# A change to a kernel

A Trainium2 kernel in raw Bass. Each change is traced through the code before it is run; then its result is given, and at the end why.

## The inputs

The reference program's inputs, by name, type and shape:

~~~text
L0_attn_x: float32 [8, 256, 128]
L0_attn_Wq: float32 [8, 128, 128]
L0_attn_bq: float32 [8, 128]
L0_attn_Wk: float32 [8, 128, 128]
L0_attn_bk: float32 [8, 128]
L0_attn_Wv: float32 [8, 128, 128]
L0_attn_bv: float32 [8, 128]
L0_attn_Wo: float32 [8, 128, 128]
L0_attn_bo: float32 [8, 128]
L0_attn_ln1_s: float32 [8, 128]
L0_attn_ln1_b: float32 [8, 128]
L0_attn_Wf1: float32 [8, 128, 512]
L0_attn_bf1: float32 [8, 512]
L0_attn_Wf2: float32 [8, 512, 128]
L0_attn_bf2: float32 [8, 128]
L0_attn_ln2_s: float32 [8, 128]
L0_attn_ln2_b: float32 [8, 128]
L0_ffn_router_w: float32 [128, 8]
L0_ffn_gate_w: float32 [8, 128, 128]
L0_ffn_up_w: float32 [8, 128, 128]
L0_ffn_down_w: float32 [8, 128, 128]
L0_ffn_shared_gate_w: float32 [128, 256]
L0_ffn_shared_up_w: float32 [128, 256]
L0_ffn_shared_down_w: float32 [256, 128]
L0_c: float32 [8, 128]
L0_wmod: float32 [128, 768]
~~~

## The kernel

This version passes the check below. Parts that the changes do not touch are left out, as marked.

~~~python
import math
from contextlib import ExitStack
import concourse.bass as bass
from concourse import mybir
ALU = mybir.AluOpType
ACT = mybir.ActivationFunctionType
F32 = mybir.dt.float32
F32R = mybir.dt.float32r
BF16 = mybir.dt.bfloat16
AX_X = mybir.AxisListType.X
P = 128
NB, L, D = 8, 256, 128
LAYERS, F = 8, 512
E = 8
G = 512
CH = NB * L // G
HB = G // L
T = G // P
FJ = F // P
NI = LAYERS * CH
SHARED = 2
U = SHARED + E
FIRST = 2
EPS_LN, EPS_Z, EPS_MOD = 1e-6, 1e-6, 1e-5
LN_SET = "natural_log_exp_and_others"
def adaln_block(nc, x, w_qkv, w_o, w_f1, w_f2, v_a, v_bo, v_ln1, v_bf1, v_bf2, v_ln2, c_t, w_mod,
                w_router, w_unit, ident_in, select_in, lower_in, out):
    with ExitStack() as ctx:
        def sb(name, shape, dt=F32):
            return ctx.enter_context(nc.sbuf_tensor(name, shape, dt))
        def sem(name):
            return ctx.enter_context(nc.semaphore(name))
        ident = sb("ident", [P, P])
        wqkv = sb("wqkv", [P, 3 * P])
        wo = sb("wo", [P, P])
        wf1 = sb("wf1", [P, F])
        wf2 = sb("wf2", [P, FJ, P])
        va = sb("va", [P, 3])
        vbo = sb("vbo", [P, 1])
# ... lines 40 to 42 left out
        vln2 = sb("vln2", [P, 2])
        x0 = sb("x0", [P, CH, T, D])
        xs = [sb(f"xs{c}", [P, G]) for c in range(CH)]
        x2 = [sb(f"x2_{c}", [P, G]) for c in range(CH)]
        vt = [sb(f"vt{c}", [P, G]) for c in range(CH)]
        ek, eq = sb("ek", [P, G]), sb("eq", [P, G])
        mk, mq = sb("mk", [P, G]), sb("mq", [P, G])
        kk, qk, kv_full = sb("kk", [P, G]), sb("qk", [P, G]), sb("kv_full", [P, G])
        lden, dd = sb("lden", [P, G]), sb("dd", [P, G])
        bk1, elu_q_sb, kpos = sb("bk1", [P, 1]), sb("elu_q_sb", [P, G]), sb("kpos", [P, HB])
        ksum, kvsum, rk = sb("ksum", [P, HB]), sb("kvsum", [P, HB]), sb("rk", [P, HB])
        nck = sb("nck", [P, HB])
        g1, y1, g2, y2 = sb("g1", [P, G]), sb("y1", [P, G]), sb("g2", [P, G]), sb("y2", [P, G])
# ... lines 56 to 63 left out
        c_eps, c_lneps, c_half = sb("c_eps", [P, 1]), sb("c_lneps", [P, 1]), sb("c_half", [P, T])
# ... lines 65 to 71 left out
        wr = sb("wr", [P, E])
        wu = sb("wu", [P, U, 3, P])
        wu_hi, wu_lo = sb("wu_hi", [P, U, 3, P], F32R), sb("wu_lo", [P, U, 3, P], F32R)
        h_hi = [sb(f"h_hi{i}", [P, G], F32R) for i in range(2)]
        h_lo = [sb(f"h_lo{i}", [P, G], F32R) for i in range(2)]
        sel32, sel = sb("sel32", [3 * E, E * P]), sb("sel", [P, E * P], F32R)
        lower = sb("lower", [P, E * E])
        zf = sb("zf", [P, G])
# ... lines 80 to 84 left out
        rank, comb, comb2 = sb("rank", [P, T, E]), sb("comb", [P, T, E]), sb("comb2", [P, T, E])
        cs = sb("cs", [P, T, 2, E])
        cst = [sb(f"cst{i}", [P, G], F32R) for i in range(2)]
        sg = [sb(f"sg{i}", [P, G]) for i in range(2)]
        su = [sb(f"su{i}", [P, G]) for i in range(2)]
        sc = [sb(f"sc{i}", [P, G]) for i in range(3)]
        sc_hi = [sb(f"sc_hi{i}", [P, G], F32R) for i in range(2)]
        sc_lo = [sb(f"sc_lo{i}", [P, G], F32R) for i in range(2)]
        yf = sb("yf", [P, G])
        ot = [sb(f"ot{i}", [P, T, D]) for i in range(2)]
        bank = [ctx.enter_context(nc.psum_tensor(f"bank{i}", [P, G], F32)) for i in range(8)]
        ps_k, ps_q, ps_v, ps_f0, ps_f1, ps_b, ps_d, ps_y = bank
        ps_ff = [ps_f0, ps_f1, ps_y, ps_k]
        gate_bank, up_bank = [ps_k, ps_f1], [ps_b, ps_f0]
        def gates(i):
            return gate_bank[i % 2] if i else ps_v
        ld = {k: sem(f"ld_{k}") for k in ("const", "mod", "moe", "wqkv", "va", "wo", "vbo", "vln1",
                                          "wf1", "vbf1", "wf2", "vbf2", "vln2")}
        ld["x0"] = [sem(f"ld_x0_{c}") for c in range(CH)]
        consts_set, padded = sem("consts_set"), sem("padded")
        silu_c, mod_mm, mod_copied, mod_done = sem("silu_c"), sem("mod_mm"), sem("mod_copied"), sem("mod_done")
        ga_parts = sem("ga_parts")
        k_mm, q_mm, v_mm = sem("k_mm"), sem("q_mm"), sem("v_mm")
        ek_ready, eq_ready = sem("ek_ready"), sem("eq_ready")
        bk1_ready, elu_q, kpos_ready = sem("bk1_ready"), sem("elu_q"), sem("kpos_ready")
        mk_ready, k_ready, mq_ready, q_ready = sem("mk_ready"), sem("k_ready"), sem("mq_ready"), sem("q_ready")
        rk_ready, kv_ready, nck_ready = sem("rk_ready"), sem("kv_ready"), sem("nck_ready")
        lden_ready, dd_ready, v_ready = sem("lden_ready"), sem("dd_ready"), sem("v_ready")
        wo_mm, g1_ready, y1_ready = sem("wo_mm"), sem("g1_ready"), sem("y1_ready")
        ff1_mm, h_ready, ff2_mm, g2_ready, y2_ready = (sem("ff1_mm"), sem("h_ready"), sem("ff2_mm"),
                                                       sem("g2_ready"), sem("y2_ready"))
        x2_ready, x_ready = sem("x2_ready"), sem("x_ready")
        to_tm = {k: sem(f"to_tm{k}") for k in "BDF"}
        bn_done = {k: sem(f"bn_done{k}") for k in "IBDF"}
        agg_done = {k: sem(f"agg_done{k}") for k in "IBDF"}
        var_ready = {k: sem(f"var_ready{k}") for k in "IBDF"}
# ... lines 121 to 136 left out
        out_rows = out.rearrange("(c h p j) d -> p c h j d", c=CH, h=HB, p=P)
        def buf(k, n):
            return f"F{n % 2}" if k == "F" else f"I{n}" if k == "I" else k
        def rows_of(k, n):
            return hf[n][:].rearrange("p (t d) -> p t d", t=T) if k == "I" else xh[k][:]
        def half(ap, h):
            return ap[:, h * L:(h + 1) * L]
        def has(n):
            return not isinstance(n, int) or 0 <= n < NI
        def wait(eng, s, value):
            if not isinstance(value, int) or value > 0:
                eng.wait_ge(s, value)
        def routed(i):
            return i // U * E + max(i % U - SHARED, 0)
        def run(extra, place):
            if extra and place in extra:
                extra[place]()
        def splits(i):
            return min(max(i - FIRST, 0), CH * U - FIRST - 2)
        def unit_done(eng, i):
            if i % U >= SHARED:
                eng.wait_ge(sc_ready, routed(i) + 1)
            else:
                eng.wait_ge(su_ready, i + 1)
        def slots(eng, one_slot, extra=None):
            one_slot(0, 0, 0, extra)
            for s in range(1, CH - 1):
                one_slot(s, s % CH, s // CH)
            with eng.Fori(0, LAYERS - 1) as i:
                for j in range(CH):
                    s = CH - 1 + j
                    one_slot(i * CH + s, s % CH, i + s // CH)
            one_slot(NI - 1, CH - 1, LAYERS - 1)
        block = ctx.enter_context(nc.Block())
        @block.sync
        def _(sp):
            for c in range(CH):
                x0_rows = x0[:, c, :, :].rearrange("p (h j) d -> p h j d", h=HB)
                sp.dma_start(x0_rows, x_rows[:, c]).then_inc(ld["x0"][c], 16)
                if c == 0:
                    sp.dma_start(ident[:], ident_in).then_inc(ld["const"], 16)
            def layer_loads(l, first):
                if not first:
                    sp.wait_ge(v_mm, CH * l)
                    sp.dma_start(wqkv[:], w_qkv[l]).then_inc(ld["wqkv"], 16)
                    sp.wait_ge(kv_ready, CH * l)
                    sp.wait_ge(elu_q, CH * l)
                    sp.wait_ge(bk1_ready, l)
                    sp.dma_start(va[:], v_a[l]).then_inc(ld["va"], 16)
                if not first:
                    sp.wait_ge(wo_mm, CH * l)
                sp.dma_start(wo[:], w_o[l]).then_inc(ld["wo"], 16)
                if not first:
                    sp.wait_ge(g1_ready, CH * l)
                sp.dma_start(vbo[:], v_bo[l]).then_inc(ld["vbo"], 16)
                if not first:
                    sp.wait_ge(x2_ready, HB * CH * l)
                sp.dma_start(vln1[:], v_ln1[l]).then_inc(ld["vln1"], 16)
                if not first:
                    sp.wait_ge(ff1_mm, FJ * CH * l)
                sp.dma_start(wf1[:], w_f1[l]).then_inc(ld["wf1"], 16)
                if not first:
                    sp.wait_ge(h_ready, FJ * CH * l)
                sp.dma_start(vbf1[:], v_bf1[l]).then_inc(ld["vbf1"], 16)
                if not first:
                    sp.wait_ge(ff2_mm, CH * l)
                sp.dma_start(wf2[:], w_f2[l]).then_inc(ld["wf2"], 16)
                if not first:
                    sp.wait_ge(g2_ready, CH * l)
                sp.dma_start(vbf2[:], v_bf2[l]).then_inc(ld["vbf2"], 16)
                if not first:
                    sp.wait_ge(x_ready, CH * l + CH)
                sp.dma_start(vln2[:], v_ln2[l]).then_inc(ld["vln2"], 16)
            layer_loads(0, True)
            sp.dma_start(wr[:], w_router).then_inc(ld["moe"], 16)
            sp.dma_start(sel32[:], select_in).then_inc(ld["moe"], 16)
            sp.dma_start(lower[:], lower_in).then_inc(ld["moe"], 16)
            for u in range(U):
                sp.dma_start(wu[:, u], w_unit[:, u]).then_inc(ld["moe"], 16)
            with sp.Fori(1, LAYERS) as l:
                layer_loads(l, False)
            for c in range(CH):
                sp.wait_ge(ot_ready, c + 1)
                ot_rows = ot[c % 2][:, :, :].rearrange("p (h j) d -> p h j d", h=HB)
                sp.dma_start(out_rows[:, c], ot_rows).then_inc(stored[c % 2], 16)
            for i in range(2):
                sp.wait_ge(stored[i], 16 * CH // 2)
        MOE_LOADS = 16 * (3 + U)
        ORDER = list(range(FIRST, U)) + list(range(FIRST))
        @block.tensor
        def _(pe):
            def transposes(out_bank, src, done):
                for j in range(T):
                    t = src[:, j, :] if len(src.shape) == 3 else src[:, j * P:(j + 1) * P]
                    mm = nc.tensor.transpose(out_bank[:, j * P:(j + 1) * P], t, ident[:])
                mm.then_inc(done, 1)
# ... lines 233 to 239 left out
            def keep_awake(n, out_bank):
                for _ in range(n):
                    nc.tensor.transpose(out_bank[:, 0:P], ident[:], ident[:])
            def first_to_fm(c):
                pe.wait_ge(normed["I"], c + 1)
                transposes([ps_f0, ps_f1, ps_b, ps_d][c], rows_of("I", c), to_fm["I"])
            def rest_to_fm():
                for c in range(1, CH):
                    first_to_fm(c)
            first_to_fm(0)
            def slot(s, c, l, extra=None):
                a, b, f, d = s, s - 1, s - 2, s - 3
                if has(a):
                    pe.wait_ge(x_ready, a + 1)
                    if c == 0:
                        pe.wait_ge(ld["wqkv"], 4 * a + 16)
                    if has(a - 3):
                        pe.wait_ge(h_ready, 4 * (a - 3) + 4)
                    elif has(a - 1):
                        pe.wait_ge(k_ready, a)
                    nc.tensor.matmul(ps_k[:], wqkv[:, 0:P], xs[c][:], start=True, stop=True).then_inc(k_mm, 1)
                    if has(a - 1):
                        pe.wait_ge(elu_q, a)
                    nc.tensor.matmul(ps_q[:], wqkv[:, P:2 * P], xs[c][:], start=True, stop=True).then_inc(q_mm, 1)
                    if has(a - 1):
                        pe.wait_ge(kv_ready, a)
                    nc.tensor.matmul(half(ps_v, 0), wqkv[:, 2 * P:3 * P], half(xs[c], 0), start=True, stop=True)
                if has(f):
                    pe.wait_ge(normed["B"], f + 1)
                    transposes(ps_b, xh["B"], to_fm["B"])
                if has(a):
                    nc.tensor.matmul(half(ps_v, 1), wqkv[:, 2 * P:3 * P], half(xs[c], 1),
                                     start=True, stop=True).then_inc(v_mm, 1)
                run(extra, "start")
                def last_norm_to_tm():
                    pe.wait_ge(y2_ready, d + 1)
                    pe.wait_ge(x_ready, d + CH)
                    transposes(ps_d, y2, to_tm["D"])
                if has(d) and has(b):
                    last_norm_to_tm()
                def ff1(j):
                    if j == 0:
                        wait(pe, g2_ready, f)
                        if isinstance(f, int) and f == 0:
                            pe.wait_ge(mod_copied, 1)
                        if (c - 2) % CH == 0:
                            pe.wait_ge(ld["wf1"], 4 * f + 16)
                    if j == 3:
                        pe.wait_ge(k_ready, a + 1 if has(a) else NI)
                        if not has(a):
                            pe.wait_ge(h_ready, 4 * f)
                    if j == 0:
                        for h in range(HB):
                            pe.wait_ge(x2_ready, HB * f + h + 1)
                            mm = nc.tensor.matmul(half(ps_ff[0], h), wf1[:, 0:P], half(x2[(c - 2) % CH], h),
                                                  start=True, stop=True)
                    else:
                        mm = nc.tensor.matmul(ps_ff[j][:], wf1[:, j * P:(j + 1) * P], x2[(c - 2) % CH][:],
                                              start=True, stop=True)
                    mm.then_inc(ff1_mm, 1)
                def ff2(j):
                    if j == 0 and (c - 2) % CH == 0:
                        pe.wait_ge(ld["wf2"], 4 * f + 16)
                    pe.wait_ge(h_ready, 4 * f + j + 1)
                    mm = nc.tensor.matmul(ps_f0[:], wf2[:, j, :], hid[:, j, :], start=(j == 0), stop=(j == FJ - 1))
                    if j == FJ - 1:
                        mm.then_inc(ff2_mm, 1)
                if has(f):
                    ff1(0)
                    ff1(1)
                    ff1(2)
                    if not has(a):
                        ff1(3)
                if has(b):
                    pe.wait_ge(v_ready, b + 1)
                    if (c - 1) % CH == 0:
                        pe.wait_ge(ld["wo"], 4 * b + 16)
                    wait(pe, x2_ready, HB * b)
                    if isinstance(b, int) and b == 0:
                        pe.wait_ge(x_ready, CH)
                    nc.tensor.matmul(ps_b[:], wo[:], vt[(c - 1) % CH][:], start=True, stop=True).then_inc(wo_mm, 1)
                if has(d) and not has(b):
                    last_norm_to_tm()
                run(extra, "before ff2")
                if has(f):
                    ff2(0)
                    if has(a):
                        ff1(3)
                run(extra, "middle")
                if has(f):
                    ff2(1)
                if has(b):
                    pe.wait_ge(y1_ready, b + 1)
                    transposes(ps_b, y1, to_tm["B"])
                if has(d):
                    pe.wait_ge(normed["D"], d + 1)
                    transposes(ps_d, xh["D"], to_fm["D"])
                if has(f):
                    ff2(2)
                    ff2(3)
            slots(pe, slot, {"middle": rest_to_fm})
            last = NI - 1
# ... lines 342 to 383 left out
            def last_to_fm():
                pe.wait_ge(normed["D"], NI)
                transposes(ps_v, xh["D"], to_fm["D"])
# ... lines 387 to 455 left out
            def scores_0():
                pe.wait_ge(ld["moe"], MOE_LOADS)
                scores(0)
            def unit_0():
                gate(0)
                up(0)
# ... lines 462 to 496 left out
        def _(act):
# ... lines 498 to 504 left out
            def first_norm(c):
                act.wait_ge(to_fm["I"], c + 1)
                for h in range(HB):
                    b = c * HB + h
                    ev = nc.scalar.activation(half(xs[c], h), half([ps_f0, ps_f1, ps_b, ps_d][c], h), ACT.Identity,
                                              bias=mod[:, 0, b:b + 1], scale=m1[:, 0, b:b + 1])
                ev.then_inc(x_ready, 1)
            def rest_of_first_norm():
                for c in range(1, CH):
                    first_norm(c)
            first_norm(0)
            act.wait_ge(consts_set, 4)
            def slot(s, c, l, extra=None):
                a, b, f, d = s, s - 1, s - 2, s - 3
                if has(d):
                    act.wait_ge(ff2_mm, d + 1)
                    if (c - 3) % CH == 0:
                        act.wait_ge(ld["vbf2"], 4 * d + 16)
                    nc.scalar.activation(g2[:], ps_f0[:], ACT.Gelu_apprx_tanh, bias=vbf2[:, 0:1]).then_inc(g2_ready, 1)
                run(extra, "start")
                if (has(a) or has(b)) and not (isinstance(s, int) and s == 1):
                    nc.scalar.preload_act_table_set(LN_SET)
                if has(b):
                    act.wait_ge(q_ready, b + 1)
                    nc.scalar.activation(lden[:], qk[:], ACT.Ln, bias=c_eps[:, 0:1]).then_inc(lden_ready, 1)
                    act.wait_ge(lden_ready, b + 1)
                    nc.scalar.activation(dd[:], lden[:], ACT.Exp, bias=c_lneps[:, 0:1], scale=-1.0).then_inc(dd_ready, 1)
                if has(a):
                    act.wait_ge(k_mm, a + 1)
                    if c == 0:
                        act.wait_ge(ld["va"], 4 * a + 16)
                    nc.scalar.activation(ek[:], ps_k[:], ACT.Exp, bias=va[:, 0:1]).then_inc(ek_ready, 1)
                    act.wait_ge(q_mm, a + 1)
                    nc.scalar.activation(eq[:], ps_q[:], ACT.Exp, bias=va[:, 1:2]).then_inc(eq_ready, 1)
                for j in range(FJ):
                    if has(f):
                        act.wait_ge(ff1_mm, 4 * f + j + 1)
                        if j == 0 and (c - 2) % CH == 0:
                            act.wait_ge(ld["vbf1"], 4 * f + 16)
                        nc.scalar.activation(hid[:, j, :], ps_ff[j][:], ACT.Gelu_apprx_tanh,
                                             bias=vbf1[:, j:j + 1]).then_inc(h_ready, 1)
                    if j == 0:
                        run(extra, "after the first gelu")
                    if j == 0 and has(b):
                        act.wait_ge(wo_mm, b + 1)
                        if (c - 1) % CH == 0:
                            act.wait_ge(ld["vbo"], 4 * b + 16)
                        nc.scalar.activation(g1[:], ps_b[:], ACT.Gelu_apprx_tanh, bias=vbo[:, 0:1]).then_inc(g1_ready, 1)
                    if j == 1:
                        run(extra, "middle")
                    if j == 3:
                        run(extra, "before the last norm")
                    if j == 3 and has(d):
                        act.wait_ge(to_fm["D"], d + 1)
                        if (c - 3) % CH == 0:
                            act.wait_ge(ld["vln2"], 4 * d + 16)
                        nc.scalar.activation(xs[(c - 3) % CH][:], ps_d[:], ACT.Identity,
                                             bias=vln2[:, 1:2], scale=vln2[:, 0:1]).then_inc(x_ready, 1)
                run(extra, "end")
            slots(act, slot, {"middle": rest_of_first_norm})
            act.wait_ge(ld["moe"], MOE_LOADS)
            def second_norm(c):
                act.wait_ge(to_fm["F"], c + 1)
                for h in range(HB):
                    b = c * HB + h
                    ev = nc.scalar.activation(half(hf[c], h), half(ps_v, h), ACT.Identity,
                                              bias=mod[:, 3, b:b + 1], scale=m1[:, 1, b:b + 1])
                ev.then_inc(hf_ready, 1)
# ... lines 573 to 647 left out
        def _(pool):
# ... lines 649 to 653 left out
            nc.gpsimd.memset(c_lneps[:], math.log(EPS_Z)).then_inc(consts_set, 1)
            nc.gpsimd.memset(c_tiny[:], 1e-30).then_inc(consts_set, 1)
            pool.wait_ge(consts_set, 4)
            def rstd(k, n):
                pool.wait_ge(var_ready[k], n + 1)
                nc.gpsimd.tensor_tensor(rs[buf(k, n)][:], ve[buf(k, n)][:], c_half[:], ALU.pow).then_inc(rstd_ready[k], 1)
            for c in range(CH):
                rstd("I", c)
            def slot(s, c, l, extra=None):
                a, b, d = s, s - 1, s - 3
                if has(d):
                    pool.wait_ge(g2_ready, d + 1)
                    nc.gpsimd.tensor_tensor(y2[:], g2[:], x2[(c - 3) % CH][:], ALU.add).then_inc(y2_ready, 1)
                    rstd("D", d)
                if has(b):
                    pool.wait_ge(g1_ready, b + 1)
                    nc.gpsimd.tensor_tensor(y1[:], g1[:], xs[(c - 1) % CH][:], ALU.add).then_inc(y1_ready, 1)
                if has(a):
                    pool.wait_ge(elu_q, a + 1)
                    pool.wait_ge(k_ready, a + 1)
                    nc.gpsimd.tensor_tensor(kpos[:], ksum[:], c_tiny[:], ALU.add).then_inc(kpos_ready, 1)
                    for h in range(HB):
                        qh = nc.gpsimd.tensor_scalar(half(qk, h), half(elu_q_sb, h), 1.0, ksum[:, h:h + 1],
                                                     ALU.add, ALU.mult)
                    qh.then_inc(q_ready, 1)
                run(extra, "end")
                if has(b):
                    rstd("B", b)
            def split_weights_lo(us):
                for u in us:
                    pool.wait_ge(wu_hi_ready, ORDER.index(u) + 1)
                    nc.gpsimd.tensor_tensor(wu_lo[:, u, :, :], wu[:, u, :, :], wu_hi[:, u, :, :].bitcast(F32),
                                            ALU.subtract).then_inc(wu_lo_ready, 1)
            slots(pool, slot)
            slot(NI, 0, LAYERS, {"end": lambda: rstd("F", 0)})
            split_weights_lo(ORDER[:2])
            slot(NI + 1, 1, LAYERS)
            split_weights_lo(ORDER[2:4])
            pool.wait_ge(g2_ready, NI)
            nc.gpsimd.tensor_tensor(y2[:], g2[:], x2[CH - 1][:], ALU.add).then_inc(y2_ready, 1)
            def split_h(c):
                if c >= 2:
# ... lines 696 to 701 left out
            for i in range(FIRST, CH * U - 2):
# ... lines 703 to 713 left out
                if k >= 2:
                    pool.wait_ge(down_mm, i - 1)
                nc.gpsimd.tensor_tensor(sc_lo[k % 2][:], sc[i % 3][:], sc_hi[k % 2][:].bitcast(F32),
                                        ALU.subtract).then_inc(sc_lo_ready, 1)
                if k + 6 < U:
                    split_weights_lo(ORDER[k + 6:k + 7])
        @block.vector
        def _(dve):
            def stats(k, n, src, eps):
                q = buf(k, n)
                for j in range(T):
                    bn = nc.vector.bn_stats(st[q][:, j, :], src[:, j, :])
                bn.then_inc(bn_done[k], 1)
                dve.wait_ge(bn_done[k], n + 1)
                s_even, s_odd = st[q][:, :, 1:3], st[q][:, :, 4:6]
                nc.vector.tensor_tensor(dif[q][:], s_even[:, :, 0], s_odd[:, :, 0], ALU.subtract)
                nc.vector.scalar_tensor_tensor(out=sq[q][:], in0=s_even[:, :, 1], scalar=D * eps, in1=s_odd[:, :, 1],
                                               op0=ALU.add, op1=ALU.add).then_inc(agg_done[k], 1)
                dve.wait_ge(agg_done[k], 3 * n + 1)
                nc.vector.scalar_tensor_tensor(out=dif2[q][:], in0=dif[q][:], scalar=0.25, in1=dif[q][:],
                                               op0=ALU.mult, op1=ALU.mult).then_inc(agg_done[k], 1)
                dve.wait_ge(agg_done[k], 3 * n + 2)
                nc.vector.scalar_tensor_tensor(out=ve[q][:], in0=sq[q][:], scalar=1.0 / D, in1=dif2[q][:],
                                               op0=ALU.mult, op1=ALU.add).then_inc(var_ready[k], 1)
                nc.vector.scalar_tensor_tensor(out=mean[q][:], in0=dif[q][:], scalar=-0.5, in1=s_even[:, :, 0],
                                               op0=ALU.mult, op1=ALU.add).then_inc(agg_done[k], 1)
            def normalize(k, n, src):
                q = buf(k, n)
                dve.wait_ge(agg_done[k], 3 * n + 3)
                dve.wait_ge(rstd_ready[k], n + 1)
                for j in range(T):
                    ap = nc.vector.tensor_scalar(rows_of(k, n)[:, j, :], src[:, j, :], mean[q][:, j:j + 1], rs[q][:, j:j + 1],
                                                 ALU.subtract, ALU.mult)
                ap.then_inc(normed[k], 1)
            def tiles(ps):
                return ps[:].rearrange("p (t d) -> p t d", t=T)
# ... lines 750 to 771 left out
            def slot(s, c, l, extra=None):
                a, b, f, d = s, s - 1, s - 2, s - 3
                if has(f):
# ... lines 775 to 777 left out
                    for h in range(HB):
                        nc.vector.tensor_scalar(half(x2[(c - 2) % CH], h), half(ps_b, h), vln1[:, 0:1], vln1[:, 1:2],
                                                ALU.mult, ALU.add).then_inc(x2_ready, 1)
                if has(b):
                    dve.wait_ge(nck_ready, b + 1)
                    dve.wait_ge(dd_ready, b + 1)
                    for h in range(HB):
                        vv = nc.vector.tensor_scalar(half(vt[(c - 1) % CH], h), half(dd, h), 1.0,
                                                     nck[:, h:h + 1], ALU.subtract, ALU.mult)
                    vv.then_inc(v_ready, 1)
                run(extra, "before the last norm")
                if has(d):
                    dve.wait_ge(to_tm["D"], d + 1)
                    stats("D", d, tiles(ps_d), EPS_LN)
                if has(a):
                    if c == 0:
                        dve.wait_ge(ld["va"], 16 * l + 16)
                        nc.vector.tensor_scalar(bk1[:], va[:, 0:1], 1.0, None, ALU.add).then_inc(bk1_ready, 1)
                    dve.wait_ge(ek_ready, a + 1)
                    nc.vector.tensor_scalar(mk[:], ek[:], 1.0, None, ALU.min).then_inc(mk_ready, 1)
                    if c == 0:
                        dve.wait_ge(bk1_ready, l + 1)
                    dve.wait_ge(eq_ready, a + 1)
                    nc.vector.tensor_scalar(mq[:], eq[:], 1.0, -1.0, ALU.min, ALU.add).then_inc(mq_ready, 1)
                    dve.wait_ge(mk_ready, a + 1)
                    for h in range(HB):
                        kh = nc.vector.scalar_tensor_tensor(out=half(kk, h), in0=half(ps_k, h), scalar=bk1[:, 0:1],
                                                            in1=half(mk, h), op0=ALU.add, op1=ALU.max,
                                                            accum_out=ksum[:, h:h + 1])
                    kh.then_inc(k_ready, 1)
                run(extra, "within the last norm")
                if has(d):
                    normalize("D", d, tiles(ps_d))
                run(extra, "after the last norm")
                if has(a):
                    dve.wait_ge(mq_ready, a + 1)
                    nc.vector.scalar_tensor_tensor(out=elu_q_sb[:], in0=ps_q[:], scalar=va[:, 1:2], in1=mq[:],
                                                   op0=ALU.add, op1=ALU.max).then_inc(elu_q, 1)
# ... lines 816 to 818 left out
                if has(a):
                    dve.wait_ge(k_ready, a + 1)
                    dve.wait_ge(v_mm, a + 1)
                    for h in range(HB):
                        kv = nc.vector.scalar_tensor_tensor(out=half(kv_full, h), in0=half(ps_v, h), scalar=va[:, 2:3],
                                                            in1=half(kk, h), op0=ALU.add, op1=ALU.mult,
                                                            accum_out=kvsum[:, h:h + 1])
                    kv.then_inc(kv_ready, 1)
                    dve.wait_ge(kpos_ready, a + 1)
                    nc.vector.reciprocal(rk[:], kpos[:]).then_inc(rk_ready, 1)
                run(extra, "within the first norm")
                if has(b):
                    normalize("B", b, tiles(ps_b))
                if has(a):
                    dve.wait_ge(kv_ready, a + 1)
                    dve.wait_ge(rk_ready, a + 1)
                    nc.vector.scalar_tensor_tensor(out=nck[:], in0=kvsum[:], scalar=-1.0, in1=rk[:],
                                                   op0=ALU.mult, op1=ALU.mult).then_inc(nck_ready, 1)
            slots(dve, slot)
            STEPS = 9
            def step(n, op):
                op.then_inc(rt, 1)
                dve.wait_ge(rt, n)
            def residual(c):
                dve.wait_ge(to_tm["F"], c + 1)
                nc.vector.tensor_tensor(x0[:, c], tiles(ps_q), x0[:, c], ALU.add).then_inc(x_new, 1)
            def residual_stats(c):
                dve.wait_ge(x_new, c + 1)
                stats("F", c, x0[:, c], EPS_MOD)
            def second_norm(c):
                if c:
                    dve.wait_ge(to_fm["F"], c)
                normalize("F", c, x0[:, c])
# ... lines 852 to 854 left out
            def v4(t):
                return t[:].rearrange("p t (a b) -> p t a b", a=E)
# ... lines 857 to 922 left out
                    stats("D", NI - 1, tiles(ps_v), EPS_LN)
                if i == U + 3:
                    normalize("D", NI - 1, tiles(ps_v))
# ... lines 926 to 943 left out
def kernel(**inputs):
# ... lines 945 to 947 left out
    def w(name):
        return np.asarray(inputs[name])
    def stack(*names):
        return np.ascontiguousarray(np.stack([w(n) for n in names], axis=-1))
# ... lines 952 to 955 left out
    sg = w("L0_ffn_shared_gate_w").reshape(D, 2, P)
    su = w("L0_ffn_shared_up_w").reshape(D, 2, P)
# ... lines 958 to 983 left out
    args = [nc.dram_tensor(k, a.shape, mybir.dt.from_np(a.dtype), kind="ExternalInput").ap() for k, a in arrays.items()]
    result = nc.dram_tensor("out_0", (NB * L, D), F32, kind="ExternalOutput").ap()
# ... lines 986 to 989 left out
~~~

## The check

Each version is built for the chip and then run in the instruction-level simulator with its race detector on. The run must end, and the outputs must be finite and agree with the reference within bounds. A version can fail by a data race, a semaphore race, a deadlock, NaN or inf, wrong values, a read of memory that it has not written, or a refusal by the build. The simulator fills memory that was never written with NaN and refuses most reads of bytes that still belong to an earlier tile. The race detector takes semaphore waits and drains, with what follows from them, as order. Queue order serves between TensorE's matmuls and transposes, except in the row-tile case below; on another engine it does not order a compute instruction's write after an earlier compute instruction's read, whatever the distance. It also counts as data races, when nothing orders them, two engines on one PSUM bank and 32-partition quadrant, reads included; two matmuls from different row tiles of one tiling mode into one bank and quadrant; and two Pool instructions in which different Q7 cores both read or both write the same 16 partitions, the cores being counted from each operand's start partition. A wait on an engine's compute instruction covers its earlier compute instructions. Most reads of SBUF or PSUM bytes last written under another tensor's name are refused, padding included.

## Change 1, to the kernel above

~~~diff
--- before.py
+++ after.py
@@ -32,6 +32,7 @@
             return ctx.enter_context(nc.semaphore(name))
         ident = sb("ident", [P, P])
         wqkv = sb("wqkv", [P, 3 * P])
+        wqkv_hi, wqkv_lo = sb("wqkv_hi", [P, 3 * P], F32R), sb("wqkv_lo", [P, 3 * P], F32R)
         wo = sb("wo", [P, P])
         wf1 = sb("wf1", [P, F])
         wf2 = sb("wf2", [P, FJ, P])
@@ -43,6 +44,8 @@
         vln2 = sb("vln2", [P, 2])
         x0 = sb("x0", [P, CH, T, D])
         xs = [sb(f"xs{c}", [P, G]) for c in range(CH)]
+        xs_hi = [sb(f"xs_hi{c}", [P, G], F32R) for c in range(CH)]
+        xs_lo = [sb(f"xs_lo{c}", [P, G], F32R) for c in range(CH)]
         x2 = [sb(f"x2_{c}", [P, G]) for c in range(CH)]
         vt = [sb(f"vt{c}", [P, G]) for c in range(CH)]
         ek, eq = sb("ek", [P, G]), sb("eq", [P, G])
@@ -72,8 +75,7 @@
         wr = sb("wr", [P, E])
         wu = sb("wu", [P, U, 3, P])
         wu_hi, wu_lo = sb("wu_hi", [P, U, 3, P], F32R), sb("wu_lo", [P, U, 3, P], F32R)
-        h_hi = [sb(f"h_hi{i}", [P, G], F32R) for i in range(2)]
-        h_lo = [sb(f"h_lo{i}", [P, G], F32R) for i in range(2)]
+        h_hi, h_lo = xs_hi[:2], xs_lo[:2]
         sel32, sel = sb("sel32", [3 * E, E * P]), sb("sel", [P, E * P], F32R)
         lower = sb("lower", [P, E * E])
         zf = sb("zf", [P, G])
@@ -85,11 +87,9 @@
         rank, comb, comb2 = sb("rank", [P, T, E]), sb("comb", [P, T, E]), sb("comb2", [P, T, E])
         cs = sb("cs", [P, T, 2, E])
         cst = [sb(f"cst{i}", [P, G], F32R) for i in range(2)]
-        sg = [sb(f"sg{i}", [P, G]) for i in range(2)]
-        su = [sb(f"su{i}", [P, G]) for i in range(2)]
+        sg, su = [ek, eq], [mk, mq]
         sc = [sb(f"sc{i}", [P, G]) for i in range(3)]
-        sc_hi = [sb(f"sc_hi{i}", [P, G], F32R) for i in range(2)]
-        sc_lo = [sb(f"sc_lo{i}", [P, G], F32R) for i in range(2)]
+        sc_hi, sc_lo = xs_hi[2:], xs_lo[2:]
         yf = sb("yf", [P, G])
         ot = [sb(f"ot{i}", [P, T, D]) for i in range(2)]
         bank = [ctx.enter_context(nc.psum_tensor(f"bank{i}", [P, G], F32)) for i in range(8)]
@@ -114,6 +114,8 @@
         ff1_mm, h_ready, ff2_mm, g2_ready, y2_ready = (sem("ff1_mm"), sem("h_ready"), sem("ff2_mm"),
                                                        sem("g2_ready"), sem("y2_ready"))
         x2_ready, x_ready = sem("x2_ready"), sem("x_ready")
+        x_hi_ready, x_lo_ready = sem("x_hi_ready"), sem("x_lo_ready")
+        wq_hi_ready, wq_lo_ready = sem("wq_hi_ready"), sem("wq_lo_ready")
         to_tm = {k: sem(f"to_tm{k}") for k in "BDF"}
         bn_done = {k: sem(f"bn_done{k}") for k in "IBDF"}
         agg_done = {k: sem(f"agg_done{k}") for k in "IBDF"}
@@ -141,6 +143,10 @@
             return hf[n][:].rearrange("p (t d) -> p t d", t=T) if k == "I" else xh[k][:]
         def half(ap, h):
             return ap[:, h * L:(h + 1) * L]
+        def plain(a):
+            return isinstance(a, int) and a < CH - 1
+        def splits_next(s, c):
+            return c == CH - 1 and not (isinstance(s, int) and s == NI - 1)
         def has(n):
             return not isinstance(n, int) or 0 <= n < NI
         def wait(eng, s, value):
@@ -158,10 +164,10 @@
                 eng.wait_ge(sc_ready, routed(i) + 1)
             else:
                 eng.wait_ge(su_ready, i + 1)
-        def slots(eng, one_slot, extra=None):
-            one_slot(0, 0, 0, extra)
-            for s in range(1, CH - 1):
-                one_slot(s, s % CH, s // CH)
+        def slots(eng, one_slot, *extras):
+            extras = extras + (None,) * (CH - 1 - len(extras))
+            for s in range(CH - 1):
+                one_slot(s, s % CH, s // CH, extras[s])
             with eng.Fori(0, LAYERS - 1) as i:
                 for j in range(CH):
                     s = CH - 1 + j
@@ -177,7 +183,8 @@
                     sp.dma_start(ident[:], ident_in).then_inc(ld["const"], 16)
             def layer_loads(l, first):
                 if not first:
-                    sp.wait_ge(v_mm, CH * l)
+                    sp.wait_ge(v_mm, CH * l - 1)
+                    sp.wait_ge(wq_lo_ready, l)
                     sp.dma_start(wqkv[:], w_qkv[l]).then_inc(ld["wqkv"], 16)
                     sp.wait_ge(kv_ready, CH * l)
                     sp.wait_ge(elu_q, CH * l)
@@ -205,7 +212,7 @@
                     sp.wait_ge(g2_ready, CH * l)
                 sp.dma_start(vbf2[:], v_bf2[l]).then_inc(ld["vbf2"], 16)
                 if not first:
-                    sp.wait_ge(x_ready, CH * l + CH)
+                    sp.wait_ge(x_hi_ready, CH * l + 1)
                 sp.dma_start(vln2[:], v_ln2[l]).then_inc(ld["vln2"], 16)
             layer_loads(0, True)
             sp.dma_start(wr[:], w_router).then_inc(ld["moe"], 16)
@@ -249,49 +256,75 @@
             first_to_fm(0)
             def slot(s, c, l, extra=None):
                 a, b, f, d = s, s - 1, s - 2, s - 3
+                third = {"k": 0, "v": 2 * P, "q": P}
+                def qkv_high(key, bank):
+                    w = slice(third[key], third[key] + P)
+                    if plain(a):
+                        return nc.tensor.matmul(bank[:], wqkv[:, w], xs[c][:], start=True, stop=True)
+                    nc.tensor.matmul(bank[:], wqkv_hi[:, w], xs_hi[c][:], start=True, stop=False)
+                    return nc.tensor.matmul(bank[:], wqkv_lo[:, w], xs_hi[c][:], start=False, stop=False)
+                def qkv_low(key, bank):
+                    w = slice(third[key], third[key] + P)
+                    return nc.tensor.matmul(bank[:], wqkv_hi[:, w], xs_lo[c][:], start=False, stop=True)
                 if has(a):
                     pe.wait_ge(x_ready, a + 1)
-                    if c == 0:
-                        pe.wait_ge(ld["wqkv"], 4 * a + 16)
+                    if plain(a):
+                        pe.wait_ge(ld["wqkv"], 16)
+                    else:
+                        pe.wait_ge(x_hi_ready, a - CH + 2)
+                    if not plain(a) and (c == 0 or c == CH - 1):
+                        pe.wait_ge(wq_hi_ready, l + 1)
+                        pe.wait_ge(wq_lo_ready, l + 1)
                     if has(a - 3):
                         pe.wait_ge(h_ready, 4 * (a - 3) + 4)
                     elif has(a - 1):
                         pe.wait_ge(k_ready, a)
-                    nc.tensor.matmul(ps_k[:], wqkv[:, 0:P], xs[c][:], start=True, stop=True).then_inc(k_mm, 1)
+                    km = qkv_high("k", ps_k)
+                    if plain(a):
+                        km.then_inc(k_mm, 1)
+                    if has(a - 1):
+                        pe.wait_ge(kv_ready, a)
+                    vm = qkv_high("v", ps_v)
+                    if plain(a):
+                        vm.then_inc(v_mm, 1)
                     if has(a - 1):
                         pe.wait_ge(elu_q, a)
-                    nc.tensor.matmul(ps_q[:], wqkv[:, P:2 * P], xs[c][:], start=True, stop=True).then_inc(q_mm, 1)
-                    if has(a - 1):
-                        pe.wait_ge(kv_ready, a)
-                    nc.tensor.matmul(half(ps_v, 0), wqkv[:, 2 * P:3 * P], half(xs[c], 0), start=True, stop=True)
+                    qm = qkv_high("q", ps_q)
+                    if plain(a):
+                        qm.then_inc(q_mm, 1)
                 if has(f):
                     pe.wait_ge(normed["B"], f + 1)
                     transposes(ps_b, xh["B"], to_fm["B"])
-                if has(a):
-                    nc.tensor.matmul(half(ps_v, 1), wqkv[:, 2 * P:3 * P], half(xs[c], 1),
-                                     start=True, stop=True).then_inc(v_mm, 1)
+                if has(a) and not plain(a):
+                    pe.wait_ge(x_lo_ready, a - CH + 2)
+                    qkv_low("k", ps_k).then_inc(k_mm, 1)
+                    qkv_low("q", ps_q).then_inc(q_mm, 1)
                 run(extra, "start")
                 def last_norm_to_tm():
                     pe.wait_ge(y2_ready, d + 1)
                     pe.wait_ge(x_ready, d + CH)
+                    if has(d + CH - 1) and not (isinstance(d, int) and d == 0):
+                        pe.wait_ge(x_hi_ready, d + 1)
                     transposes(ps_d, y2, to_tm["D"])
                 if has(d) and has(b):
                     last_norm_to_tm()
+                if has(a) and not plain(a):
+                    qkv_low("v", ps_v).then_inc(v_mm, 1)
                 def ff1(j):
+                    if j == 2 and (c - 2) % CH == 0:
+                        pe.wait_ge(ld["wf1"], 4 * f + 16)
+                    if j == 2 and isinstance(f, int) and f == 0:
+                        pe.wait_ge(mod_copied, 1)
                     if j == 0:
                         wait(pe, g2_ready, f)
-                        if isinstance(f, int) and f == 0:
-                            pe.wait_ge(mod_copied, 1)
-                        if (c - 2) % CH == 0:
-                            pe.wait_ge(ld["wf1"], 4 * f + 16)
                     if j == 3:
                         pe.wait_ge(k_ready, a + 1 if has(a) else NI)
                         if not has(a):
                             pe.wait_ge(h_ready, 4 * f)
-                    if j == 0:
+                    if j == 2:
                         for h in range(HB):
                             pe.wait_ge(x2_ready, HB * f + h + 1)
-                            mm = nc.tensor.matmul(half(ps_ff[0], h), wf1[:, 0:P], half(x2[(c - 2) % CH], h),
+                            mm = nc.tensor.matmul(half(ps_ff[2], h), wf1[:, 2 * P:3 * P], half(x2[(c - 2) % CH], h),
                                                   start=True, stop=True)
                     else:
                         mm = nc.tensor.matmul(ps_ff[j][:], wf1[:, j * P:(j + 1) * P], x2[(c - 2) % CH][:],
@@ -305,11 +338,8 @@
                     if j == FJ - 1:
                         mm.then_inc(ff2_mm, 1)
                 if has(f):
+                    ff1(2)
                     ff1(0)
-                    ff1(1)
-                    ff1(2)
-                    if not has(a):
-                        ff1(3)
                 if has(b):
                     pe.wait_ge(v_ready, b + 1)
                     if (c - 1) % CH == 0:
@@ -320,14 +350,13 @@
                     nc.tensor.matmul(ps_b[:], wo[:], vt[(c - 1) % CH][:], start=True, stop=True).then_inc(wo_mm, 1)
                 if has(d) and not has(b):
                     last_norm_to_tm()
+                if has(f):
+                    ff1(1)
+                    ff1(3)
                 run(extra, "before ff2")
                 if has(f):
                     ff2(0)
-                    if has(a):
-                        ff1(3)
                 run(extra, "middle")
-                if has(f):
-                    ff2(1)
                 if has(b):
                     pe.wait_ge(y1_ready, b + 1)
                     transposes(ps_b, y1, to_tm["B"])
@@ -335,6 +364,7 @@
                     pe.wait_ge(normed["D"], d + 1)
                     transposes(ps_d, xh["D"], to_fm["D"])
                 if has(f):
+                    ff2(1)
                     ff2(2)
                     ff2(3)
             slots(pe, slot, {"middle": rest_to_fm})
@@ -512,6 +542,13 @@
             def rest_of_first_norm():
                 for c in range(1, CH):
                     first_norm(c)
+            def split_qkv_hi(l):
+                act.wait_ge(ld["wqkv"], 16 * l + 16)
+                wait(act, v_mm, CH * l)
+                nc.scalar.activation(wqkv_hi[:], wqkv[:], ACT.Copy).then_inc(wq_hi_ready, 1)
+            def first_high():
+                act.wait_ge(x_ready, CH)
+                nc.scalar.activation(xs_hi[CH - 1][:], xs[CH - 1][:], ACT.Copy).then_inc(x_hi_ready, 1)
             first_norm(0)
             act.wait_ge(consts_set, 4)
             def slot(s, c, l, extra=None):
@@ -527,41 +564,50 @@
                 if has(b):
                     act.wait_ge(q_ready, b + 1)
                     nc.scalar.activation(lden[:], qk[:], ACT.Ln, bias=c_eps[:, 0:1]).then_inc(lden_ready, 1)
-                    act.wait_ge(lden_ready, b + 1)
-                    nc.scalar.activation(dd[:], lden[:], ACT.Exp, bias=c_lneps[:, 0:1], scale=-1.0).then_inc(dd_ready, 1)
                 if has(a):
                     act.wait_ge(k_mm, a + 1)
                     if c == 0:
                         act.wait_ge(ld["va"], 4 * a + 16)
                     nc.scalar.activation(ek[:], ps_k[:], ACT.Exp, bias=va[:, 0:1]).then_inc(ek_ready, 1)
+                if has(b):
+                    act.wait_ge(lden_ready, b + 1)
+                    nc.scalar.activation(dd[:], lden[:], ACT.Exp, bias=c_lneps[:, 0:1], scale=-1.0).then_inc(dd_ready, 1)
+                if has(a):
                     act.wait_ge(q_mm, a + 1)
                     nc.scalar.activation(eq[:], ps_q[:], ACT.Exp, bias=va[:, 1:2]).then_inc(eq_ready, 1)
+                if has(b):
+                    act.wait_ge(wo_mm, b + 1)
+                    if (c - 1) % CH == 0:
+                        act.wait_ge(ld["vbo"], 4 * b + 16)
+                    nc.scalar.activation(g1[:], ps_b[:], ACT.Gelu_apprx_tanh, bias=vbo[:, 0:1]).then_inc(g1_ready, 1)
                 for j in range(FJ):
                     if has(f):
-                        act.wait_ge(ff1_mm, 4 * f + j + 1)
+                        act.wait_ge(ff1_mm, 4 * f + (2, 3, 1, 4)[j])
                         if j == 0 and (c - 2) % CH == 0:
                             act.wait_ge(ld["vbf1"], 4 * f + 16)
                         nc.scalar.activation(hid[:, j, :], ps_ff[j][:], ACT.Gelu_apprx_tanh,
                                              bias=vbf1[:, j:j + 1]).then_inc(h_ready, 1)
                     if j == 0:
                         run(extra, "after the first gelu")
-                    if j == 0 and has(b):
-                        act.wait_ge(wo_mm, b + 1)
-                        if (c - 1) % CH == 0:
-                            act.wait_ge(ld["vbo"], 4 * b + 16)
-                        nc.scalar.activation(g1[:], ps_b[:], ACT.Gelu_apprx_tanh, bias=vbo[:, 0:1]).then_inc(g1_ready, 1)
                     if j == 1:
                         run(extra, "middle")
                     if j == 3:
                         run(extra, "before the last norm")
+                    if j == 3 and has(a) and splits_next(s, c):
+                        split_qkv_hi(l + 1)
                     if j == 3 and has(d):
                         act.wait_ge(to_fm["D"], d + 1)
                         if (c - 3) % CH == 0:
                             act.wait_ge(ld["vln2"], 4 * d + 16)
                         nc.scalar.activation(xs[(c - 3) % CH][:], ps_d[:], ACT.Identity,
                                              bias=vln2[:, 1:2], scale=vln2[:, 0:1]).then_inc(x_ready, 1)
+                        if has(s + 1):
+                            act.wait_ge(v_mm, d + 1)
+                            nc.scalar.activation(xs_hi[(c - 3) % CH][:], ps_d[:], ACT.Identity,
+                                                 bias=vln2[:, 1:2], scale=vln2[:, 0:1]).then_inc(x_hi_ready, 1)
                 run(extra, "end")
-            slots(act, slot, {"middle": rest_of_first_norm})
+            slots(act, slot, {"middle": rest_of_first_norm}, None,
+                  {"before the last norm": lambda: (split_qkv_hi(0), first_high())})
             act.wait_ge(ld["moe"], MOE_LOADS)
             def second_norm(c):
                 act.wait_ge(to_fm["F"], c + 1)
@@ -659,6 +705,10 @@
                 nc.gpsimd.tensor_tensor(rs[buf(k, n)][:], ve[buf(k, n)][:], c_half[:], ALU.pow).then_inc(rstd_ready[k], 1)
             for c in range(CH):
                 rstd("I", c)
+            def split_x_lo(c, n):
+                pool.wait_ge(x_ready, n + CH)
+                pool.wait_ge(x_hi_ready, n + 1)
+                nc.gpsimd.tensor_tensor(xs_lo[c][:], xs[c][:], xs_hi[c][:].bitcast(F32), ALU.subtract).then_inc(x_lo_ready, 1)
             def slot(s, c, l, extra=None):
                 a, b, d = s, s - 1, s - 3
                 if has(d):
@@ -679,12 +729,16 @@
                 run(extra, "end")
                 if has(b):
                     rstd("B", b)
+                if has(d) and has(s + 1):
+                    pool.wait_ge(v_mm, d + 1)
+                    split_x_lo((c - 3) % CH, d + 1)
+                run(extra, "last")
             def split_weights_lo(us):
                 for u in us:
                     pool.wait_ge(wu_hi_ready, ORDER.index(u) + 1)
                     nc.gpsimd.tensor_tensor(wu_lo[:, u, :, :], wu[:, u, :, :], wu_hi[:, u, :, :].bitcast(F32),
                                             ALU.subtract).then_inc(wu_lo_ready, 1)
-            slots(pool, slot)
+            slots(pool, slot, None, None, {"last": lambda: split_x_lo(CH - 1, 0)})
             slot(NI, 0, LAYERS, {"end": lambda: rstd("F", 0)})
             split_weights_lo(ORDER[:2])
             slot(NI + 1, 1, LAYERS)
@@ -719,11 +773,13 @@
                     split_weights_lo(ORDER[k + 6:k + 7])
         @block.vector
         def _(dve):
-            def stats(k, n, src, eps):
+            def stats_of_rows(k, n, src):
                 q = buf(k, n)
                 for j in range(T):
                     bn = nc.vector.bn_stats(st[q][:, j, :], src[:, j, :])
                 bn.then_inc(bn_done[k], 1)
+            def variance(k, n, eps):
+                q = buf(k, n)
                 dve.wait_ge(bn_done[k], n + 1)
                 s_even, s_odd = st[q][:, :, 1:3], st[q][:, :, 4:6]
                 nc.vector.tensor_tensor(dif[q][:], s_even[:, :, 0], s_odd[:, :, 0], ALU.subtract)
@@ -737,6 +793,9 @@
                                                op0=ALU.mult, op1=ALU.add).then_inc(var_ready[k], 1)
                 nc.vector.scalar_tensor_tensor(out=mean[q][:], in0=dif[q][:], scalar=-0.5, in1=s_even[:, :, 0],
                                                op0=ALU.mult, op1=ALU.add).then_inc(agg_done[k], 1)
+            def stats(k, n, src, eps):
+                stats_of_rows(k, n, src)
+                variance(k, n, eps)
             def normalize(k, n, src):
                 q = buf(k, n)
                 dve.wait_ge(agg_done[k], 3 * n + 3)
@@ -779,32 +838,40 @@
                         nc.vector.tensor_scalar(half(x2[(c - 2) % CH], h), half(ps_b, h), vln1[:, 0:1], vln1[:, 1:2],
                                                 ALU.mult, ALU.add).then_inc(x2_ready, 1)
                 if has(b):
+                    dve.wait_ge(kv_ready, b + 1)
+                    dve.wait_ge(rk_ready, b + 1)
+                    nc.vector.scalar_tensor_tensor(out=nck[:], in0=kvsum[:], scalar=-1.0, in1=rk[:],
+                                                   op0=ALU.mult, op1=ALU.mult).then_inc(nck_ready, 1)
+                run(extra, "before the last norm")
+                if has(d):
+                    dve.wait_ge(to_tm["D"], d + 1)
+                    stats_of_rows("D", d, tiles(ps_d))
+                if has(b):
                     dve.wait_ge(nck_ready, b + 1)
                     dve.wait_ge(dd_ready, b + 1)
                     for h in range(HB):
                         vv = nc.vector.tensor_scalar(half(vt[(c - 1) % CH], h), half(dd, h), 1.0,
                                                      nck[:, h:h + 1], ALU.subtract, ALU.mult)
                     vv.then_inc(v_ready, 1)
-                run(extra, "before the last norm")
-                if has(d):
-                    dve.wait_ge(to_tm["D"], d + 1)
-                    stats("D", d, tiles(ps_d), EPS_LN)
                 if has(a):
                     if c == 0:
                         dve.wait_ge(ld["va"], 16 * l + 16)
                         nc.vector.tensor_scalar(bk1[:], va[:, 0:1], 1.0, None, ALU.add).then_inc(bk1_ready, 1)
                     dve.wait_ge(ek_ready, a + 1)
                     nc.vector.tensor_scalar(mk[:], ek[:], 1.0, None, ALU.min).then_inc(mk_ready, 1)
+                if has(d):
+                    variance("D", d, EPS_LN)
+                if has(a):
                     if c == 0:
                         dve.wait_ge(bk1_ready, l + 1)
-                    dve.wait_ge(eq_ready, a + 1)
-                    nc.vector.tensor_scalar(mq[:], eq[:], 1.0, -1.0, ALU.min, ALU.add).then_inc(mq_ready, 1)
                     dve.wait_ge(mk_ready, a + 1)
                     for h in range(HB):
                         kh = nc.vector.scalar_tensor_tensor(out=half(kk, h), in0=half(ps_k, h), scalar=bk1[:, 0:1],
                                                             in1=half(mk, h), op0=ALU.add, op1=ALU.max,
                                                             accum_out=ksum[:, h:h + 1])
                     kh.then_inc(k_ready, 1)
+                    dve.wait_ge(eq_ready, a + 1)
+                    nc.vector.tensor_scalar(mq[:], eq[:], 1.0, -1.0, ALU.min, ALU.add).then_inc(mq_ready, 1)
                 run(extra, "within the last norm")
                 if has(d):
                     normalize("D", d, tiles(ps_d))
@@ -824,17 +891,18 @@
                                                             in1=half(kk, h), op0=ALU.add, op1=ALU.mult,
                                                             accum_out=kvsum[:, h:h + 1])
                     kv.then_inc(kv_ready, 1)
-                    dve.wait_ge(kpos_ready, a + 1)
-                    nc.vector.reciprocal(rk[:], kpos[:]).then_inc(rk_ready, 1)
+                    if splits_next(s, c):
+                        split_qkv_lo(l + 1)
                 run(extra, "within the first norm")
                 if has(b):
                     normalize("B", b, tiles(ps_b))
                 if has(a):
-                    dve.wait_ge(kv_ready, a + 1)
-                    dve.wait_ge(rk_ready, a + 1)
-                    nc.vector.scalar_tensor_tensor(out=nck[:], in0=kvsum[:], scalar=-1.0, in1=rk[:],
-                                                   op0=ALU.mult, op1=ALU.mult).then_inc(nck_ready, 1)
-            slots(dve, slot)
+                    dve.wait_ge(kpos_ready, a + 1)
+                    nc.vector.reciprocal(rk[:], kpos[:]).then_inc(rk_ready, 1)
+            def split_qkv_lo(l):
+                dve.wait_ge(wq_hi_ready, l + 1)
+                nc.vector.tensor_tensor(wqkv_lo[:], wqkv[:], wqkv_hi[:].bitcast(F32), ALU.subtract).then_inc(wq_lo_ready, 1)
+            slots(dve, slot, None, None, {"within the first norm": lambda: split_qkv_lo(0)})
             STEPS = 9
             def step(n, op):
                 op.then_inc(rt, 1)
~~~

### Trace

1. Diff in order.
   - Buffers: adds `wqkv_hi/lo`, `xs_hi/xs_lo` (four each). `h_hi/h_lo`, `sc_hi/sc_lo`, `sg`, `su` become aliases.
   - Semaphores `x_hi_ready`, `x_lo_ready`, `wq_hi_ready`, `wq_lo_ready`; helpers `plain`, `splits_next`; `slots` takes extras for slots 0 to 2.
   - SP: `wqkv` reload waits `v_mm` CH*l-1 and `wq_lo_ready` l; `vln2` waits `x_hi_ready`.
   - PE: three-term QKV into `ps_k`, `ps_v`, `ps_q`; ff1 order 2, 0, 1, 3; `ff2(1)` later.
   - ACT: `split_qkv_hi`, `first_high`, a second evacuation of `ps_d`; `ek` before `dd`; `g1` before the gelus.
   - Pool: `split_x_lo`.
   - DVE: `stats` is cut in two; `nck`, `vt`, `mq`, `rk` move; `split_qkv_lo`.

2. Space: 3072 + 16384 bytes per partition arrive and 12 tiles of 2048 leave (24576), so the total shrinks by 5120. The aliases keep dtypes: `ek`, `mk` are F32 as `sg`, `su` were.

3. Do the x counts agree? CH = 4. `first_high` in slot 2 writes `xs_hi[3]`, count 1; PE a=3 waits `x_hi_ready, a - CH + 2` = 1. Slot 3, d=0 writes `xs_hi[0]`, count 2; a=4 waits 2. Pool makes the same counts of `x_lo_ready`. At s=30, d=27 gives 29 for a=31, which waits 29. At s=31 `has(s + 1)` is false. SP's `x_hi_ready, CH * l + 1` at l=1 is 5, made by d=3, the last reader of layer 0's `vln2`; at l=7 it is 29, made by d=27.

4. Are the splits read while being overwritten? ACT's `xs_hi` write waits `v_mm, d + 1`. For non-plain d that increment is on the last of nine matmuls, `qkv_low("v", ps_v)`, and PE waited `x_lo_ready` before it, so Pool's read is covered too. Pool waits the same `v_mm` before `xs_lo`. The plain d = 0..2 never read these tiles.

5. Is `wqkv` reloaded under a reader? For plain slots the order is k, v, q, and `vm.then_inc(v_mm, 1)` precedes the q matmul. So `v_mm` 3 alone leaves a=2's q matmul reading `wqkv`. The second wait is `wq_lo_ready, 1`. DVE issues `split_qkv_lo(0)` in slot 2 after `dve.wait_ge(eq_ready, a + 1)` = 3, and ACT made `eq` after `q_mm` 3. The q read is therefore ordered before the DMA. Both splits' reads of `wqkv` are covered by the same wait.

6. `wqkv_hi` is rewritten in slot 3 by `split_qkv_hi(1)` after `ld["wqkv"]` 32 and `v_mm` 4; a=3's final matmul gave the 4. `wqkv_lo` follows `wq_hi_ready` 2. PE a=4, l=1 waits 2 for each; a=3, l=0 waits 1. In the loop's i=6, slot 27 splits layer 7; s=31 splits none. DMA 2 cannot satisfy an earlier wait for 16, since it needs `v_mm` 3 and `wq_lo_ready` 1.

7. Do these waits form a cycle in slot 3? The DMA needs only slot-2 work. ACT reaches the split after hid 3, needing `ff1_mm` 4. PE issues `ff1(3)` after `k_ready` 4, which DVE gives before its `wq_hi_ready` wait. PE's wo needs `v_ready`, which needs `dd`. `dd` now follows `ek`, whose `k_mm` comes from low products issued before ff1. `to_tm["D"]`, awaited by DVE before vt, is also issued before wo. `normed["D"]` is issued on DVE before the lo split. No edge returns.

8. PSUM banks. `ps_d`: after ACT's second read the next PE write is `last_norm_to_tm`, which waits `x_hi_ready, d + 1`; d-1 produced exactly that. `ps_k` high waits `h_ready 4 * (a - 3) + 4`, and `ps_v` high waits `kv_ready, a`. `ps_q` waits `elu_q, a`. The open accumulation groups have three separate banks; transposes between them go to `ps_b` and `ps_d`. By the PSUM page of the Trainium skill a start clears only its own bank's bits, so the sums survive.

9. ff1 order: increments come as j = 2, 0, 1, 3, and ACT waits `(2, 3, 1, 4)[j]`: j=0 needs 2, j=1 needs 3, j=2 needs 1. The x2, `wf1` and `mod_copied` waits moved to j=2, now first. `ps_y`'s old reader, gelu 2 of f-1, is closed by the previous `ff2(3)` wait. `wait(pe, g2_ready, f)` still precedes `ff1(0)` on `ps_f0`.

10. DVE moves. `nck` waits `kv_ready` and `rk_ready` of b; the next write of `kvsum` comes after DVE's wait on `nck_ready`. Does overwriting `nck` race with the last vt? vt gives `v_ready`; wo, g1 and ACT's later `ek` in the next slot follow, and a DVE wait on that comes only after `nck`. A nearer chain is needed: DVE's `normalize("D")` does not supply it for early slots. In slot s-1, ACT's wo-dependent g1 feeds y1, then PE's B transposes; the B statistics feed `rstd("B")`, which `normalize("B")` waits for before the new `nck`. The printed PE line waits `y1_ready` and signals `to_tm["B"]`; the DVE wait on it sits in lines left out. In loop slots a printed substitute exists: slot s-1's `split_qkv_lo`, but only for c=3. The `stats` lines for B are partly unseen, yet B data cannot be normalized without them.

11. Other reuse. `kpos`: the reciprocal moved later, but Pool's next write waits `k_ready, a + 1`, a later DVE instruction. `ksum`: ACT's Ln waits `q_ready` before `ek`, and DVE waits `ek_ready` before kk. `mq`: the old elu_q read is followed through PE's `elu_q` wait, `q_mm`, `eq_ready`. `ek`: from slot 3 on, `ff1(3)` of the previous slot waited `k_ready`, and its gelu gates k high; in slots 1 and 2 k high waits `k_ready` itself. `lden` and `dd`: g1 in the previous slot followed vt.

12. Tail. `sg`, `su`, `h_hi`, `sc_hi` reuse tiles whose last QKV use is a=31. The writes lie in left-out lines. The place of the DVE extra "before the last norm" now precedes vt; whether a tail slot passes such an extra, and whether it waits on a later PE extra, is also left out, so no fault can be shown.

13. No printed fault is found. The riskiest new access is the `wqkv` reload against a=2's q matmul, closed by `sp.wait_ge(wq_lo_ready, l)` through DVE's `eq_ready` wait. Residual risk lies in the unseen tail extras, as deadlock or a race. The forecast is a pass.

Verdict before the run: it passes the check (chance of passing: 77 in 100).

### Result

The version passed the check. It also gave the right result on a Trainium2 chip.

## Why change 1 passed

A near version failed with a data race:

~~~text
RaceCondition: Single-core race (core 0)
WRITE(vln2) without proper synchronization with prior op READ(vln2) which is Activation instruction #80, but this WRITE is only synchronized with Activation instructions through #79. The current op is SDMA packets on HWDGE queue of SP (qSPDynamicHW) engines 0,1,2,3,4,5,6,7,8,9,10,11,12,13,14,15 (#35 on engine 0).
Prior Instruction I-1734 : ACT Activation wait:S[v_mm]>=R[Activation_tmp_1573] out=[dt.float32r@xs_hi3_set:[[512, 128], [1, 512]]] in=[dt.float32@bank6_set:[[512, 128], [1, 512]], dt.float32@vln2_set+1:[[2, 128], [1, 1]], dt.float32@vln2_set:[[2, 128], [1, 1]], 0] func=ActivationFunctionType.Identity  update:S[x_hi_ready]++1
[cut]
~~~

From that version to this one:

~~~diff
--- before.py
+++ after.py
@@ -213,5 +213,5 @@
                 sp.dma_start(vbf2[:], v_bf2[l]).then_inc(ld["vbf2"], 16)
                 if not first:
-                    sp.wait_ge(x_ready, CH * l + CH)
+                    sp.wait_ge(x_hi_ready, CH * l + 1)
                 sp.dma_start(vln2[:], v_ln2[l]).then_inc(ld["vln2"], 16)
             layer_loads(0, True)
~~~

The place that could most easily have broken is the reload of `vln2`. ACT now reads it twice in each of slots 3 to 30: once to write `xs`, with `x_ready`, and again after `act.wait_ge(v_mm, d + 1)` to write `xs_hi`, with `x_hi_ready`.

For l=1 the near version waits `x_ready` for 4 + 4 = 8. The first norm gives 4 and d=0..3 give 5 to 8, so 8 is met by d=3's first Identity. Its second Identity may still be reading `vln2`. The message names that pair: the SP write of `vln2` against Activation #80, output `xs_hi3`, input `bank6` (`ps_d`), update `x_hi_ready`, with order only through #79.

This version waits `sp.wait_ge(x_hi_ready, CH * l + 1)`, which is 5. `first_high` gives 1 and d=0..3 give 2 to 5, so the wait is met by the second read itself and covers the first. At l=7 it is 29, from d=27.

The deciding rule, stated by the check and shown by the message, is that a wait on an engine's compute instruction covers that instruction and its earlier compute instructions, not a later one. The chip run gave the right result; the near version's chip run is not printed.

The trace in hindsight. The forecast was right. Step 3 decided it, with the `vln2` wait of 5 made by d=3; step 13 ranked the `wqkv` reload as riskier.

Step 7, "needing `ff1_mm` 4": in slot 3 f=1, so ACT waits 8.

Step 10, "a printed substitute exists ... but only for c=3": in each of slots 1 to 31 DVE's `kpos_ready` wait follows Pool's y1, which waited `g1_ready` and through it `wo_mm` and `v_ready`. Its leaning on left-out lines was unneeded.

Step 12, "tiles whose last QKV use is a=31": `h_hi` is `xs_hi[:2]`, last used at a=28 and a=29.

Step 12's doubt about the tail extras rested on left-out lines; the pass settles it for the simulator.

To carry over. When a change adds a second read of a buffer after the instruction whose semaphore guards its reload, check that the reload waits for the second reader's increment or for a later one ordered behind it, as `wq_lo_ready` is behind the q matmul in step 5, and count it through the first and last layers.
